# A change to a kernel

A Trainium2 kernel in raw Bass. Each change is traced through the code before it is run; then its result is given, and at the end why.

## The inputs

From the reference program:

~~~python
kernel_name = 'mk_perceiver_d2_seqx_r8_e2c65c'
~~~

The reference program's inputs, by name, type and shape:

~~~text
x: float32 [4, 128, 128]
ctx_1024: float32 [4, 2048, 128]
L0_xattn_Wq: float32 [128, 128]
L0_xattn_bq: float32 [128]
L0_xattn_Wk: float32 [128, 128]
L0_xattn_bk: float32 [128]
L0_xattn_Wv: float32 [128, 128]
L0_xattn_bv: float32 [128]
L0_xattn_Wo: float32 [128, 128]
L0_xattn_bo: float32 [128]
L0_attn_W_in: float32 [128, 512]
L0_attn_conv_w: float32 [256, 1, 4]
L0_attn_conv_b: float32 [256]
L0_attn_W_x: float32 [256, 40]
L0_attn_W_dt: float32 [8, 256]
L0_attn_b_dt: float32 [256]
L0_attn_A_log: float32 [256, 16]
L0_attn_D: float32 [256]
L0_attn_W_out: float32 [256, 128]
L0_ffn_w_gate: float32 [512, 128]
L0_ffn_w_up: float32 [512, 128]
L0_ffn_w_down: float32 [128, 512]
L1_xattn_Wg: float32 [128, 128]
L1_xattn_bg: float32 [128]
L1_xattn_Wo: float32 [128, 128]
L1_xattn_bo: float32 [128]
L1_attn_w_qkv: float32 [384, 128]
L1_attn_w_proj: float32 [128, 128]
L1_attn_b_proj: float32 [128]
L1_attn_rel_bias_table: float32 [32, 16]
L1_ffn_W1: float32 [512, 128]
L1_ffn_b1: float32 [512]
L1_ffn_W2: float32 [128, 512]
L1_ffn_b2: float32 [128]
~~~

## The kernel

This version passes the check below. Parts that the changes do not touch are left out, as marked.

~~~python
from contextlib import ExitStack
import concourse.bass as bass
from concourse import mybir
ALU = mybir.AluOpType
ACT = mybir.ActivationFunctionType
F32 = mybir.dt.float32
BF16 = mybir.dt.bfloat16
AX = mybir.AxisListType.X
P = 128
NB = 4
D = 128
T = NB * P
NH, HD = 16, 8
HG = 4
NG = NH // HG
KEYS = 2048
NC = KEYS // P
DH = 2
NS = 16
DTR = 8
CONV = 4
INNER = 512
IC = INNER // P
NDA = 4
NBUCKET = 32
EPS = 1e-5
REGION = 15104
HIGHEST = 3.4e38
ROUND = 12582912.0
INV255 = 1.0 / 255.0
INV127 = 1.0 / 127.0
BC = 2 * NS
DBC = 3 * BC + DTR
EARLY = [("x", T), ("ident", P), ("wqT", D), ("wkT", D), ("wvT", D)]
COLS = [("bq", 1), ("bk", 1), ("bv", 1), ("head_mask", HG), ("conv_b", DH), ("b_dt", DH), ("d_skip", DH),
        ("a_log", DH * NS), ("b1", IC), ("bg", 1), ("one_hot", BC), ("woT", D), ("head_rows", D)]
LATE = [("w_in", 4 * P), ("w_x", DH * DBC), ("w_dt", DH * P), ("w_out", DH * D), ("w_gateT", INNER),
        ("w_upT", INNER), ("w_downT", INNER), ("w1T", INNER), ("w2T", INNER), ("wgT", D), ("wo1", D),
        ("wqkvT", 3 * D), ("w_projT", D), ("bias_table", NH), ("bias_hot", 2 * P)]
ROWS = ["bo0", "bo1", "b_proj", "b2"]
LAG = 2
INVERSE, INVERSE_T, VALUES, SCALE, PROJECT, ADD, RSTD, NORM, TURN = 6, 7, 8, 9, 10, 11, 11, 12, 13
def due(t, stage):
    b = (t - stage) // NG
    return b if (t - stage) % NG == 0 and 0 <= b < NB else None
WEIGHTS = 9
LAST_TURN, LAST_QK = 2, 6
CHANNELS = {17: [(0, 0)], 18: [(0, 1)], 23: [(0, "gates"), (1, "gates")], 25: [(1, 0), (1, 1)]}
FILLS = {"early_in": 20, "bc_parts": 16, "hidden": 12, "hidden_rest": 12, "swiglu_out": 4}
SSM_GROUPS = [(0, 2, [(0, 0), (0, 2 * P)], (1, 0)), (2, 3, [(2, 0), (2, P)], (2, 2 * P)),
              (3, 4, [(3, 0), (5, 0)], (4, 0))]
def places(fields):
    at, out = 0, {}
    for name, width in fields:
        out[name] = (at, at + width)
        at += width
    return out, at
def two_layers(nc, early, cols, late, rows, ctx_T, taps, ctx, out):
    st = ExitStack()
    with st:
        def sb(name, shape, dt=F32):
            return st.enter_context(nc.sbuf_tensor(name, shape, dt))
        def sem(name):
            return st.enter_context(nc.semaphore(name))
# ... lines 65 to 71 left out
        def E(name):
            return early_sb[:, ea[name][0]:ea[name][1]]
        def C(name, i=0, n=1):
            return cols_sb[:, co[name][0] + i:co[name][0] + i + n]
        def L(name):
            return late_sb[:, la[name][0]:la[name][1]]
        def row(name):
            return rows_sb[:, ROWS.index(name), :]
        ident = E("ident")
        ctx_T_sb = sb("ctx_T_sb", [P, NB, NC, P])
        ctx_sb = sb("ctx_sb", [P, NB, NC, D])
        bias_vec = sb("bias_vec", [NH, 2 * P])
        REL = 2 * P - 1
        bias_dram = nc.dram_tensor("bias_scratch", (NH, P * (REL + 2)), F32)
        X = [E("x").rearrange("p (b d) -> p b d", b=NB)]
# ... lines 87 to 97 left out
        ident_b = sb("ident_b", [P, P], BF16)
        one_hot_b = sb("one_hot_b", [P, BC], BF16)
        v_T = sb("v_T", [P, P])
        k_groups = sb("k_groups", [P, NG, T])
# ... lines 102 to 111 left out
        def turn(branch, shape, dt=F32, at=None):
            size = 1
            for n in shape:
                size *= n
            words = size if dt == F32 else size // 2
            at = used.get(branch, 0) if at is None else at
            used[branch] = at + words
            assert used[branch] <= REGION, (branch, used[branch])
            flat = region[:, at:at + words]
            if dt != F32:
                flat = flat.bitcast(dt)
            if len(shape) == 1:
                return flat
            names = "abcdef"[:len(shape)]
            return flat.rearrange(f"p ({' '.join(names)}) -> p {' '.join(names)}", **dict(zip(names, shape)))
        decay = turn("ssm", [NDA, T])
        wz = turn("heads", [2, HG, NG, HG, HD], at=used["ssm"])
        u = turn("ssm", [DH, T])
        gate = turn("ssm", [DH, T])
        bc_parts = sb("bc_parts", [3 * BC, T], BF16)
        delta = turn("ssm", [DH, T])
        du = turn("ssm", [DH, T])
        a_neg = sb("a_neg", [P, DH, NS])
        loop_at = used["ssm"]
        w_tap = turn("ssm", [CONV, DH * P])
        xn_pad = turn("ssm", [NB, CONV - 1 + P])
        used["ssm"] = loop_at + 4 * T
        sp = turn("ssm", [DH, 3, T])
        bc_rest = turn("ssm", [T])
        dt_low = turn("ssm", [T])
        state = turn("ssm", [3, T], at=loop_at)
        c_sb = turn("ssm", [2, T])
        read = turn("ssm", [3, T])
        skip = turn("skip", [DH, P], at=loop_at + 12 * T)
        y2 = turn("ssm", [DH, T])
        w_red = sb("w_red", [P, 5])
        w_scale = sb("w_scale", [P, 5])
        w_inv = sb("w_inv", [P, 5])
        w_tmp = sb("w_tmp", [P, INNER])
        q_heads = turn("heads", [HG, T], at=8960)
        probs_T = turn("heads", [2 * NG, HG, P])
        w_names = ["w_gateT", "w_upT", "w_downT", "w1T", "w2T"]
        wq = [sb(f"wq_{n}", [P, INNER], BF16) for n in w_names]
        w_pair = sb("w_pair", [2, 1])
        w_diag = sb("w_diag", [2, 2])
        q_abs = sb("q_abs", [P, NB])
        q_step = sb("q_step", [P, NB])
        q_inv = sb("q_inv", [P, NB])
        q_mul = sb("q_mul", [P, NB])
        q_gate = sb("q_gate", [P, NB])
        q_up = sb("q_up", [P, NB])
        q_rnd = turn("swiglu", [NB, D])
        xq = sb("xq", [P, NB, D], BF16)
        xq_T = sb("xq_T", [P, T], BF16)
        sw = turn("swiglu", [NB, INNER])
# ... lines 167 to 169 left out
        h_inv = sb("h_inv", [P, NB])
        h_mul = sb("h_mul", [P, NB])
        h_out = sb("h_out", [P, NB])
        h_rnd = turn("swiglu", [NB, INNER])
        hq = turn("swiglu", [NB, INNER], BF16)
        hq_T = turn("swiglu", [NB, IC, P], BF16)
# ... lines 176 to 186 left out
        mix_T = turn("gated", [2, P])
        g_T = turn("gated", [T])
        rel_bias = turn("gated", [NH, P])
        ext = sb("ext", [P, 2, 2, IC])
        ext_row = sb("ext_row", [2 * IC, 2])
        ext_diag = sb("ext_diag", [2 * IC, 2, 2 * IC])
        rng = sb("rng", [P, 2, 2])
        zs = sb("zs", [P, 2, 8])
        t1 = turn("mlp", [NB, D])
        t2 = turn("mlp", [NB, D])
        h_T = turn("mlp", [IC, T])
        h_r1 = turn("mlp", [IC, T])
        h_r2 = turn("mlp", [IC, T])
        h_q = turn("mlp", [IC, T], BF16)
        bank = [st.enter_context(nc.psum_tensor(f"bank{i}", [P, 512], F32)) for i in range(8)]
        def turned_xn(n, b):
            at = bank[[7 - b % 2 * 4, 6 if b else 7, 5 + b % 2, 7 if b == 3 else b][n]]
            return at[:, 3 * P:4 * P] if n == 1 else at[:, b * P:b * P + P]
        def turned_xq(b):
            return bank[0 if b % 2 else 7][:, 0:P // 2].bitcast(BF16)
        def kv_bank(v, i):
            return bank[4 if v == 0 and i == 1 else 6]
        def v_tok_at(v):
            return bank[6 if v else 4][:, 2 * P:3 * P]
        def turned_xq8(half):
            return bank[6 + half][:, 0:P].bitcast(BF16)
        names = """taps_in early_in cols_in late_in rows_in bias_out bias_in stored consts ones_set eps_set act_step dve_step
            pool_step w_red w_diag w_all w_scaled w_quant bias_vec bias_sb ln_mv ln_rstd xn xnT xnT_sb x_ready
            xb_ready q_ps q_heads wz kv_ps k_first k_sb vT_sb v_tok_ps v_ps v_sb scores neg_max probs probs_T_ps
            probs_T_sb pv inv_sum invT_ps invT_sb spread_ps o_sb attn proj gates_ps conv_ps w_tap u gate_sb dbc_ps
            bc_hi bc_parts dt_sb dt_ps sp_abs sp_exp delta du du_rest skip a_neg pads k_pads b_ps c_ps c_sb
            decay drive state read y y2 out_ps q_mul q_rnd h_mul h_rnd xq q_gate xqT xqT_sb gate_ps up_ps silu
            hid hq hqT hqT_sb down g_ps g_sb g_scores c_gate_ps c_gate row_max shift p2 p2T p2T_sb mix mix_sb
            fin ext ext_ps ext_diag rng z_inv z_out xq8 xq8T xq8T_sb hid_ps hid_sb h_round h_q down8""".split()
        S = {n: sem("s_" + n) for n in names}
        ctx_T_in = [sem(f"s_ctx_T_in{b}") for b in range(NB)]
        ctx_T_rest_in = sem("s_ctx_T_rest_in")
        ctx_in = [sem(f"s_ctx_in{b}") for b in range(NB)]
        def done(ins, name):
            return ins.then_inc(S[name], 1)
        block = st.enter_context(nc.Block())
        @block.sync
        def _(sp_):
            sp_.dma_start(early_sb[:, :], early).then_inc(S["early_in"], 16)
            for half, here in ((slice(0, NC // 2), ctx_T_in[0]), (slice(NC // 2, NC), ctx_T_rest_in)):
                sp_.dma_start(ctx_T_sb[:, 0, half, :], ctx_T[0][:, half, :]).then_inc(here, 16)
            sp_.dma_start(cols_sb[:, :], cols).then_inc(S["cols_in"], 16)
# ... lines 234 to 241 left out
            sp_.wait_ge(S["bias_sb"], 1)
            sp_.wait_ge(S["state"], 2)
            skewed = bass.AP(bias_dram, 0, [[P * (REL + 2), NH], [REL + 2, P], [1, REL]])
            sp_.dma_start(skewed, bias_vec[:, None, 0:REL].to_broadcast([NH, P, REL])).then_inc(S["bias_out"], 16)
            sp_.wait_ge(S["bias_out"], 16)
            sp_.wait_ge(S["x_ready"], 3 * NB)
# ... lines 248 to 254 left out
        def _(pool):
            steps = [0]
            def link(ins):
                done(ins, "pool_step")
                steps[0] += 1
                pool.wait_ge(S["pool_step"], steps[0])
# ... lines 261 to 263 left out
            done(pool.memset(xn_pad[:, :, 0:CONV - 1], 0.0), "pads")
            done(pool.memset(decay[:, :, 0:T:P], 0.0), "pads")
            pool.wait_ge(S["early_in"], 16)
            for i, name in enumerate(("wkT", "wvT")):
# ... lines 268 to 270 left out
            def add_bias(i, name):
                pool.wait_ge(S["rows_in"], 16)
                if i:
                    pool.wait_ge(S["x_ready"], NB * i)
                else:
                    pool.wait_ge(S["early_in"], 16)
                done(pool.tensor_tensor(xb[:, :, :], X[i], row(name)[:, None, :].to_broadcast([P, NB, D]), ALU.add),
                     "xb_ready")
# ... lines 279 to 284 left out
            def quantise_weight(i):
                top_q = 1.0 if i < 3 else 127.0
                if i:
                    pool.wait_ge(S["w_quant"], i)
                link(pool.tensor_scalar(w_tmp[:, :], L(w_names[i]), w_inv[:, i:i + 1], ROUND, ALU.mult, ALU.add))
                link(pool.tensor_scalar(w_tmp[:, :], w_tmp[:, :], -ROUND, top_q, ALU.add, ALU.min))
                done(pool.tensor_scalar(wq[i][:, :], w_tmp[:, :], -top_q, None, ALU.max), "w_quant")
            for i in range(3):
                quantise_weight(i)
            pool.wait_ge(S["delta"], DH)
            pool.wait_ge(S["u"], DH * len(SSM_GROUPS))
            done(pool.tensor_tensor(du[:, 1, :], delta[:, 1, :], u[:, 1, :], ALU.mult), "du_rest")
            for k in range(NS * DH):
                n = k // DH
                pool.wait_ge(S["state"], k + 1)
                pool.wait_ge(S["c_sb"], n + 1)
                if k >= 3:
                    pool.wait_ge(S["y"], k - 2)
                done(pool.tensor_tensor(read[:, k % 3, :], state[:, k % 3, :], c_sb[:, n % 2, :], ALU.mult), "read")
# ... lines 304 to 309 left out
        def _(act):
            steps = [0]
            def link(ins):
                done(ins, "act_step")
                steps[0] += 1
                act.wait_ge(S["act_step"], steps[0])
            def rsqrt_var(i, b):
                act.wait_ge(S["ln_mv"], NB * i + b + 1)
                link(act.activation(lnv[:, b:b + 1], mv[:, b, 1:2], ACT.Ln, bias=eps_col[:, :]))
                done(act.activation(rstd[:, b:b + 1], lnv[:, b:b + 1], ACT.Exp, scale=-0.5), "ln_rstd")
            def copy_xn_T(n, b):
                act.wait_ge(S["xnT"], NB * n + b + 1)
                dst = xn_pad[:, b, CONV - 1:] if n == 1 else xn_T[:, b * P:b * P + P]
                if n == 1:
                    act.wait_ge(S["pads"], 2)
                done(act.activation(dst, turned_xn(n, b), ACT.Copy), "xnT_sb")
            def keys(v):
                act.wait_ge(S["kv_ps"], 2 * v + 2 if v else 1)
                act.wait_ge(S["k_pads"], 1)
                for g in range(NG):
                    rows = slice(32 * g, 32 * g + 32)
                    ins = act.activation(k_groups[rows, g, v * P:v * P + P], bank[6][rows, 0:P], ACT.Identity,
                                         bias=C("bk")[rows, :])
                    if v == 0 and g < NG - 1:
                        done(ins, "k_first")
                done(ins, "k_sb")
            def values(v):
                act.wait_ge(S["kv_ps"], 2 * v + 2)
                done(act.activation(v_T[:, :], kv_bank(v, 1)[:, P:2 * P], ACT.Identity, bias=C("bv")), "vT_sb")
            def channel_inputs(i):
                b0, b1, conv_at, _ = SSM_GROUPS[i]
                n = (b1 - b0) * P
                for hf in range(DH):
                    shared = conv_at[0][0] == conv_at[1][0]
                    act.wait_ge(S["conv_ps"], DH * i + (DH if shared else hf + 1))
                    at, col = conv_at[hf]
                    done(act.activation(u[:, hf, b0 * P:b1 * P], bank[at][:, col:col + n], ACT.Silu,
                                        bias=C("conv_b", hf)), "u")
            def gates(i):
                b0, b1, _, (gate_bank, at) = SSM_GROUPS[i]
                n = (b1 - b0) * P
                act.wait_ge(S["gates_ps"], i + 1)
                done(act.activation(gate[:, :, b0 * P:b1 * P],
                                    bank[gate_bank][:, at:at + DH * n].rearrange("p (h t) -> p h t", h=DH),
                                    ACT.Silu), "gate_sb")
            def self_keys(b):
                act.wait_ge(S["kv_ps"], 2 * NB + 1 + b // (NB - 1))
                for g in range(NG):
                    rows = slice(32 * g, 32 * g + 32)
                    ins = act.activation(k_groups[rows, g, b * P:b * P + P], bank[6][rows, b * P:b * P + P], ACT.Copy)
                done(ins, "k_sb")
            def attention(ph):
                for t in range(NG * (NB - 1) + TURN + 1):
# ... lines 363 to 383 left out
                    if due(t, VALUES) is not None:
                        v = ph * NB + due(t, VALUES)
                        act.wait_ge(S["pv"], v + 1)
                        if v >= 1:
                            act.wait_ge(S["attn"], v)
                        done(act.activation(o_T[:, :], bank[5][:, 0:P], ACT.Copy), "o_sb")
                    if due(t, RSTD) is not None:
                        rsqrt_var(1 if ph == 0 else 5, due(t, RSTD))
                        if ph == 0 and due(t, RSTD) == NB - 1:
                            act.preload_act_table_set("silu_and_others")
                    if ph == 0 and due(t, TURN) is not None:
                        copy_xn_T(1, due(t, TURN))
                    if ph == 1 and t in (1, 4, LAST_QK + 1):
                        self_keys((1, 4, LAST_QK + 1).index(t) + 1)
                    if ph == 1 and t == LAST_TURN:
                        copy_xn_T(3, NB - 1)
# ... lines 400 to 411 left out
            copy_xn_T(0, 3)
            done(act.activation(one_hot_b[:, :], C("one_hot", 0, BC), ACT.Copy), "consts")
            done(act.activation(ident_b[:, :], ident, ACT.Copy), "consts")
            a_rates = a_neg[:, :, :].rearrange("p a n -> p (a n)")
            link(act.activation(a_rates, C("a_log", 0, DH * NS), ACT.Exp))
            done(act.activation(a_rates, a_rates, ACT.Copy, scale=-1.0), "a_neg")
            attention(0)
            channel_inputs(0)
# ... lines 420 to 424 left out
            for hf in range(DH):
                done(act.activation(skip[:, hf, :], ident, ACT.Copy, scale=C("d_skip", hf)), "skip")
            act.wait_ge(S["dbc_ps"], 1)
            done(act.activation(dt_low[96:96 + DTR, :], bank[6][96:96 + DTR, :], ACT.Copy), "dt_sb")
            done(act.activation(bc_parts[:, :], bank[6][0:3 * BC, :], ACT.Copy), "bc_hi")
            act.preload_act_table_set("natural_log_exp_and_others")
            for hf in range(DH):
                act.wait_ge(S["dt_ps"], hf + 1)
                done(act.activation(sp[:, hf, 0, :], bank[4 + hf][:, :], ACT.Abs, bias=C("b_dt", hf)), "sp_abs")
            for hf in range(DH):
                act.wait_ge(S["sp_abs"], hf + 1)
                link(act.activation(sp[:, hf, 2, :], sp[:, hf, 0, :], ACT.Exp, scale=-1.0))
                done(act.activation(sp[:, hf, 1, :], sp[:, hf, 2, :], ACT.Ln, bias=1.0), "sp_exp")
            def copy_c(n):
                act.wait_ge(S["c_ps"], n + 1)
                if n >= 2:
                    act.wait_ge(S["read"], DH * (n - 1))
                done(act.activation(c_sb[:, n % 2, :], bank[2][:, :], ACT.Copy), "c_sb")
            act.wait_ge(S["a_neg"], 1)
            for k in range(NS * DH):
                n, hf = k // DH, k % DH
                if hf == 0 and n:
                    copy_c(n)
                if n == 0:
                    act.wait_ge(S["delta"], hf + 1)
                if k >= NDA:
                    act.wait_ge(S["state"], k - NDA + 1)
                dst = decay[:, k % NDA, :].rearrange("p (b t) -> p b t", b=NB)[:, :, 1:]
                src = delta[:, hf, :].rearrange("p (b t) -> p b t", b=NB)[:, :, 1:]
                done(act.activation(dst, src, ACT.Exp, scale=a_neg[:, hf, n:n + 1]), "decay")
                if k == 0:
                    copy_c(0)
            for b in range(NB):
                rsqrt_var(2, b)
            act.preload_act_table_set("silu_and_others")
            for b in range(NB):
                act.wait_ge(S["q_mul"], b // 2 + 1)
                done(act.activation(q_rnd[:, b, :], xn[:, b, :], ACT.Identity, scale=q_mul[:, b:b + 1],
                                    bias=round_col[:, :]), "q_rnd")
            def copy_xq_T(b):
                act.wait_ge(S["xqT"], b + 1)
                done(act.activation(xq_T[:, b * P:b * P + P], turned_xq(b), ACT.Copy), "xqT_sb")
            def silu(b):
                act.wait_ge(S["q_gate"], 1)
                act.wait_ge(S["gate_ps"], b + 1)
                done(act.activation(sw[:, b, :], bank[1 + b % 2][:, :], ACT.Silu, scale=q_gate[:, b:b + 1]), "silu")
            def round_hidden(b):
                act.wait_ge(S["h_mul"], b // 2 + 1)
                done(act.activation(h_rnd[:, b, :], hid[:, b, :], ACT.Identity, scale=h_mul[:, b:b + 1],
                                    bias=round_col[:, :]), "h_rnd")
            def copy_hq_T(b):
                act.wait_ge(S["hqT"], b + 1)
                done(act.activation(hq_T[:, b].rearrange("p c t -> p (c t)"),
                                    bank[5 + b % 2][:, 0:256].bitcast(BF16), ACT.Copy), "hqT_sb")
            copy_xq_T(0)
            copy_xq_T(1)
            silu(0)
            silu(1)
            copy_xq_T(2)
            copy_xq_T(3)
            silu(2)
            silu(3)
            act.preload_act_table_set("natural_log_exp_and_others")
            round_hidden(0)
# ... lines 489 to 495 left out
            def copy_g(b):
                act.wait_ge(S["g_ps"], b + 1)
                done(act.activation(g_T[:, b * P:b * P + P], bank[4 + b % 2][:, b * P:b * P + P], ACT.Copy),
                     "g_sb")
            rsqrt_var(3, 0)
# ... lines 501 to 511 left out
            def copy_mix(b):
                act.wait_ge(S["mix"], 4 * (b + 1))
                if b >= 2:
                    act.wait_ge(S["fin"], b - 1)
                done(act.activation(mix_T[:, b % 2, :], bank[6][:, (b % 2) * P:(b % 2) * P + P], ACT.Copy), "mix_sb")
# ... lines 517 to 547 left out
        def _(dve):
            steps = [0]
            def link(ins):
                done(ins, "dve_step")
                steps[0] += 1
                dve.wait_ge(S["dve_step"], steps[0])
            def mark(ins):
                done(ins, "dve_step")
                steps[0] += 1
                return steps[0]
            def after(step):
                dve.wait_ge(S["dve_step"], step)
            def moments(i, b):
                if i:
                    dve.wait_ge(S["x_ready"], NB * (i - 1) + b + 1)
                link(dve.bn_stats(stats[:, b, :], X[i][:, b, :]))
                done(dve.bn_aggr(mv[:, b, :], stats[:, b, :]), "ln_mv")
            def normed(i, b):
                dve.wait_ge(S["ln_rstd"], NB * i + b + 1)
                done(dve.tensor_scalar(xn[:, b, :], X[i][:, b, :], mv[:, b, 0:1], rstd[:, b:b + 1],
                                       ALU.subtract, ALU.mult), "xn")
            def place_values(b, src):
                src = src.rearrange("p (g j d) -> p g j d", g=NG, j=HG)
                for j in range(HG):
                    ins = dve.tensor_copy(v_heads[:, b, j, :, j, :], src[:, :, j, :])
                return ins
            def keys_values(v):
                dve.wait_ge(S["v_tok_ps"], v + 1)
                done(place_values(v, v_tok_at(v)), "v_sb")
            def reduce_weight(i):
                dve.wait_ge(S["late_in"], 16)
                done(dve.tensor_reduce(w_red[:, i:i + 1], L(w_names[i]), AX, ALU.add if i < 3 else ALU.max,
                                       apply_absolute_value=True), "w_red")
            def weight_sums():
                dve.wait_ge(S["bias_vec"], 1)
                done(dve.tensor_copy(bias_vec[:, :], bank[6][0:NH, 2 * P:4 * P]), "bias_sb")
                link(dve.tensor_reduce(w_pair[:, :], bank[6][0:2, P:2 * P], AX, ALU.max))
                link(dve.tensor_scalar(w_scale[:, 0:3], bank[6][:, 0:3], 1.0 / (INNER * D), 1e-5, ALU.mult, ALU.max))
                done(dve.tensor_scalar(w_diag[:, :], ident[0:2, 0:2], w_pair[:, 0:1], None, ALU.mult), "w_diag")
            def weight_inverses():
                dve.wait_ge(S["w_all"], 1)
                link(dve.tensor_scalar(w_scale[:, 3:5], bank[6][:, 8:10], INV127, 1e-8, ALU.mult, ALU.max))
                done(dve.reciprocal(w_inv[:, :], w_scale[:, :]), "w_scaled")
            def queries(ph, b):
                dve.wait_ge(S["q_ps"], (2 if b else 1) if ph == 0 else 3 + b // (NB - 1))
                dve.wait_ge(S["cols_in"], 16)
                cols = slice(b * P, b * P + P)
                for j in range(HG):
                    if ph == 0:
                        ins = dve.tensor_scalar(q_heads[:, j, cols], bank[5][:, cols], C("bq"), C("head_mask", j),
                                                ALU.add, ALU.mult)
                    else:
                        ins = dve.tensor_scalar(q_heads[:, j, cols], bank[5][:, cols], C("head_mask", j), None,
                                                ALU.mult)
                done(ins, "q_heads")
            def token_extremes(b):
                dve.wait_ge(S["xn"], 5 * NB + b + 1)
                dve.tensor_reduce(ext[:, 0, 0, b:b + 1], xn[:, b, :], AX, ALU.max)
                done(dve.tensor_reduce(ext[:, 0, 1, b:b + 1], xn[:, b, :], AX, ALU.min, negate=True), "ext")
# ... lines 607 to 683 left out
            def range_of_all(i):
                dve.wait_ge(S["ext_ps"], 2 * i + 1)
                link(dve.tensor_reduce(ext_row[:, i:i + 1], bank[7][0:2 * IC, 384:512], AX, ALU.max))
                done(dve.tensor_scalar(ext_diag[:, i, :], ident[0:2 * IC, 0:2 * IC], ext_row[:, i:i + 1], None,
                                       ALU.mult), "ext_diag")
                dve.wait_ge(S["ext_ps"], 2 * i + 2)
                link(dve.tensor_reduce(rng[:, i, :], bank[7][:, 256:256 + 2 * IC].rearrange("p (m c) -> p m c", m=2),
                                       AX, ALU.max))
            def affine_step(i):
                z = zs[:, i, :]
                link(dve.tensor_scalar(z[:, 6:7], rng[:, i, 0:1], rng[:, i, 1:2], INV255, ALU.add, ALU.mult))
                link(dve.tensor_scalar(z[:, 0:1], z[:, 6:7], 1e-8, None, ALU.max))
                done(dve.reciprocal(z[:, 1:2], z[:, 0:1]), "z_inv")
                dve.wait_ge(S["z_inv"], i + 1)
            def affine_bounds(i, w):
                z = zs[:, i, :]
                at = mark(dve.tensor_scalar(z[:, 7:8], rng[:, i, 1:2], z[:, 1:2], ROUND, ALU.mult, ALU.add))
                done(dve.tensor_tensor(z[:, 5:6], z[:, 0:1], w_scale[:, w:w + 1], ALU.mult), "z_out")
                after(at)
                link(dve.tensor_scalar(z[:, 2:3], z[:, 7:8], ROUND, ROUND + 255.0, ALU.max, ALU.min))
                link(dve.tensor_scalar(z[:, 3:4], z[:, 2:3], -1.0, 2.0 * ROUND, ALU.mult, ALU.add))
                link(dve.tensor_scalar(z[:, 4:5], z[:, 3:4], 255.0, None, ALU.add))
            done(dve.memset(eps_col[:, :], EPS), "eps_set")
# ... lines 707 to 719 left out
            dve.wait_ge(S["bc_hi"], 1)
            for rest, end in ((bank[6], 2 * BC), (bc_rest, BC)):
                link(dve.tensor_tensor(bc_rest[0:end, :], rest[0:end, :], bc_parts[0:end, :], ALU.subtract))
                done(dve.tensor_copy(bc_parts[0:end, :], bc_rest[0:end, :]), "bc_parts")
                dve.wait_ge(S["bc_parts"], 1 if end > BC else 2)
            for hf in range(DH):
                dve.wait_ge(S["sp_abs"], hf + 1)
                ins = dve.tensor_scalar(du[:, hf, :], bank[4 + hf][:, :], C("b_dt", hf), 0.0, ALU.add, ALU.max)
            link(ins)
            def steps_of(hf):
                dve.wait_ge(S["sp_exp"], hf + 1)
                done(dve.tensor_tensor(delta[:, hf, :], du[:, hf, :], sp[:, hf, 1, :], ALU.add), "delta")
                dve.wait_ge(S["delta"], hf + 1)
                if hf == 0:
                    dve.wait_ge(S["u"], DH * (len(SSM_GROUPS) - 1) + 1)
                    done(dve.tensor_tensor(du[:, 0, :], delta[:, 0, :], u[:, 0, :], ALU.mult), "du")
            def drive(k):
                n, hf = k // DH, k % DH
                dve.wait_ge(S["b_ps"], n + 1)
                if k >= 3:
                    dve.wait_ge(S["state"], k - 2)
                done(dve.tensor_tensor(bank[3 + k % 3][:, :], du[:, hf, :], bank[n % 2][:, :], ALU.mult), "drive")
            steps_of(0)
            steps_of(1)
            dve.wait_ge(S["du"], 1)
            drive(0)
            for k in range(NS * DH):
                if k == 1:
                    dve.wait_ge(S["du_rest"], 1)
                    drive(1)
                if k and k + 1 < NS * DH:
                    drive(k + 1)
                dve.wait_ge(S["drive"], k + 1)
                dve.wait_ge(S["decay"], k + 1)
                if k >= 3:
                    dve.wait_ge(S["read"], k - 2)
                done(dve.tensor_tensor_scan(state[:, k % 3, :], decay[:, k % NDA, :], bank[3 + k % 3][:, :], 0.0,
                                            ALU.mult, ALU.add), "state")
            dve.wait_ge(S["gate_sb"], len(SSM_GROUPS))
            for hf in range(DH):
                dve.wait_ge(S["y"], DH * (NS - 1) + hf + 1)
                done(dve.tensor_tensor(y2[:, hf, :], bank[6 + hf][:, :], gate[:, hf, :], ALU.mult), "y2")
            for b in range(NB):
                dve.wait_ge(S["out_ps"], b + 1)
                done(dve.tensor_tensor(X[2][:, b, :], bank[b][:, 0:P], X[1][:, b, :], ALU.add), "x_ready")
                moments(2, b)
            def token_steps(src, size, step, inv, mul, pair, ready, between=()):
                cols = slice(2 * pair, 2 * pair + 2)
# ... lines 768 to 779 left out
                after(at)
                done(dve.tensor_scalar(mul[:, cols], inv[:, cols], 127.0, None, ALU.mult), ready)
            normed(2, 0)
            normed(2, 1)
            dve.wait_ge(S["xn"], 2 * NB + 2)
            token_steps(xn, q_abs, q_step, q_inv, q_mul, 0, "q_mul",
                        [lambda: normed(2, 2), lambda: normed(2, 3)])
            dve.wait_ge(S["xn"], 3 * NB)
            token_steps(xn, q_abs, q_step, q_inv, q_mul, 1, "q_mul")
            dve.wait_ge(S["w_scaled"], 1)
            done(dve.tensor_scalar(q_gate[:, :], q_step[:, :], w_scale[:, 0:1], INV127, ALU.mult, ALU.mult), "q_gate")
            link(dve.tensor_scalar(q_up[:, :], q_step[:, :], w_scale[:, 1:2], INV127, ALU.mult, ALU.mult))
            for b in range(NB):
                dve.wait_ge(S["q_rnd"], b + 1)
                done(dve.tensor_scalar(xq[:, b, :], q_rnd[:, b, :], -ROUND, None, ALU.add), "xq")
            def hidden(b):
                dve.wait_ge(S["silu"], b + 1)
                dve.wait_ge(S["up_ps"], b + 1)
                done(dve.scalar_tensor_tensor(hid[:, b, :], bank[3 + b % 2][:, :], q_up[:, b:b + 1], sw[:, b, :],
                                              ALU.mult, ALU.mult), "hid")
            def rounded(b):
                dve.wait_ge(S["h_rnd"], b + 1)
                done(dve.tensor_scalar(hq[:, b, :], h_rnd[:, b, :], -ROUND, None, ALU.add), "hq")
            hidden(0)
            hidden(1)
            dve.wait_ge(S["hid"], 2)
            token_steps(hid, h_abs, h_step, h_inv, h_mul, 0, "h_mul", [lambda: hidden(2)])
            hidden(3)
            dve.wait_ge(S["hid"], NB)
            token_steps(hid, h_abs, h_step, h_inv, h_mul, 1, "h_mul", [lambda: rounded(0), lambda: rounded(1)])
            link(dve.tensor_scalar(h_out[:, :], h_step[:, :], w_scale[:, 2:3], INV127, ALU.mult, ALU.mult))
            rounded(2)
# ... lines 812 to 820 left out
            def maximum(b, g):
                dve.wait_ge(S["g_scores"], 4 * b + g + 1)
                done(dve.tensor_reduce(row_max[:, b, g:g + 1], bank[g][:, :], AX, ALU.max), "row_max")
            def shifts(b):
                dve.wait_ge(S["row_max"], 4 * b + 4)
                link(dve.tensor_reduce(top[:, b:b + 1], row_max[:, b, :], AX, ALU.max))
                link(dve.tensor_tensor(top_c[:, b:b + 1], top[:, b:b + 1], c_gate[:, b:b + 1], ALU.add))
                done(dve.tensor_tensor(shift[:, b:b + 1], c_gate[:, b:b + 1], top_c[:, b:b + 1], ALU.subtract), "shift")
            def finish_gated(b):
                dve.wait_ge(S["p2"], 4 * b + 4)
                link(dve.tensor_reduce(sums[:, b:b + 1], part_sum[:, b, :], AX, ALU.add))
                link(dve.reciprocal(inv[:, b:b + 1], sums[:, b:b + 1]))
                dve.wait_ge(S["fin"], b + 1)
                dve.wait_ge(S["xb_ready"], 2)
                done(dve.scalar_tensor_tensor(X[4][:, b, :], bank[7][:, 128 + (b % 2) * P:256 + (b % 2) * P],
                                              inv[:, b:b + 1], xb[:, b, :], ALU.mult, ALU.add), "x_ready")
# ... lines 837 to 886 left out
            def clip(c):
                if c == last:
                    after(rounded_at)
                else:
                    dve.wait_ge(S["h_round"], c + 1)
                return mark(dve.tensor_scalar(h_r2[:, c, :], h_r1[:, c, :], zs[:, 1, 3:4], zs[:, 1, 4:5],
                                              ALU.max, ALU.min))
# ... lines 894 to 907 left out
        def _(pe):
            def mm(dst, lhsT, rhs, start=True, stop=True):
                return pe.matmul(dst, lhsT, rhs, start=start, stop=stop)
# ... lines 911 to 925 left out
            def keep_warm(n, at):
                for _ in range(n):
                    mm(bank[at][:, 0:2 * P], ones[:, :].bitcast(BF16)[:, 0:P], ones[:, :].bitcast(BF16))
            def keys_values(v, i):
                if v >= 2:
                    pe.wait_ge(S["v_sb"], v)
                elif v == 1:
                    pe.wait_ge(S["k_sb"], 1)
                for j in range(HG):
                    pe.wait_ge(ctx_T_rest_in if v == 0 and j >= HG // 2 else ctx_T_in[v], 16)
                    for g in range(NG):
                        ins = mm(kv_bank(v, i)[32 * g:32 * g + 32, i * P:i * P + P],
                                 wz[:, i, j, g].rearrange("p k d -> p (k d)"),
                                 ctx_T_sb[:, v, NG * j + g, :], j == 0, j == HG - 1)
                done(ins, "kv_ps")
            def turn_values(v):
                pe.wait_ge(S["k_sb"], v + 1)
                pe.wait_ge(S["vT_sb"], v + 1)
                done(pe.transpose(v_tok_at(v), v_T[:, :], ident), "v_tok_ps")
            def weight_sums():
                pe.wait_ge(S["v_sb"], NB)
                pe.wait_ge(S["late_in"], 16)
                pe.wait_ge(S["ones_set"], 1)
                pe.wait_ge(S["w_red"], 5)
                mm(bank[6][:, 0:3], ones[:, :], w_red[:, 0:3])
                pe.transpose(bank[6][0:2, P:2 * P], w_red[:, 3:5], ident)
                done(mm(bank[6][0:NH, 2 * P:4 * P], L("bias_table")[0:NBUCKET, :], L("bias_hot")[0:NBUCKET, :]), "bias_vec")
            def spread_maxima():
                pe.wait_ge(S["w_diag"], 1)
                done(mm(bank[6][:, 8:10], ones[0:2, :], w_diag[:, :]), "w_all")
# ... lines 956 to 971 left out
            def self_queries_keys(b0, b1):
                cols = slice(b0 * P, b1 * P)
                pe.wait_ge(S["xnT_sb"], 3 * NB + b1)
                if b0:
                    pe.wait_ge(S["q_heads"], NB + b0)
                    pe.wait_ge(S["k_sb"], NB + b0)
                done(mm(bank[5][:, cols], L("wqkvT")[:, 0:D], xn_T[:, cols]), "q_ps")
                done(mm(bank[6][:, cols], L("wqkvT")[:, D:2 * D], xn_T[:, cols]), "kv_ps")
            def self_values():
                pe.wait_ge(S["xnT_sb"], 4 * NB)
                for b in range(NB):
                    ins = mm(bank[7][:, b * P:b * P + P], xn_T[:, b * P:b * P + P], L("wqkvT")[:, 2 * D:3 * D])
                done(ins, "v_ps")
            def attention(ph):
                w_o = C("woT", 0, D) if ph == 0 else L("w_projT")
                for t in range(NG * (NB - 1) + TURN + 1):
# ... lines 988 to 1035 left out
                    if due(t, VALUES) is not None:
# ... lines 1037 to 1050 left out
                        done(mm(bank[7][:, P:2 * P], C("head_rows", 0, D)[0:NH, :], inv_T[:, :]), "spread_ps")
                    if ph == 0 and due(t, TURN) is not None:
                        turn_xn(1, 1, due(t, TURN))
                    if ph == 0:
# ... lines 1055 to 1060 left out
                    if ph == 1 and t == LAST_TURN + 1:
                        self_values()
                    if due(t, PROJECT) is not None:
                        v = ph * NB + due(t, PROJECT)
                        pe.wait_ge(S["attn"], v + 1)
# ... lines 1066 to 1081 left out
                channels(2, part)
            for i, (b0, b1, _, _) in enumerate(SSM_GROUPS):
                cols = slice(b0 * P, b1 * P)
                for hf in range(DH):
                    pe.wait_ge(S["u"], DH * i + hf + 1)
                    ins = mm(bank[6][0:DBC, cols], L("w_x")[:, hf * DBC:(hf + 1) * DBC], u[:, hf, cols],
                             hf == 0, hf == DH - 1)
            done(ins, "dbc_ps")
            pe.wait_ge(S["dt_sb"], 1)
            for hf in range(DH):
                done(mm(bank[4 + hf][:, :], L("w_dt")[96:96 + DTR, hf * P:hf * P + P], dt_low[96:96 + DTR, :]), "dt_ps")
            keep_warm(FILLS["bc_parts"], 7)
            pe.wait_ge(S["bc_parts"], 2)
            pe.wait_ge(S["consts"], 2)
            def spread(n):
                if n >= 2:
                    pe.wait_ge(S["drive"], DH * (n - 1))
                else:
                    pe.wait_ge(S["gate_sb"], len(SSM_GROUPS))
                done(mm(bank[n % 2][:, :], one_hot_b[0:3 * BC, n:n + 1].to_broadcast([3 * BC, P]), bc_parts[:, :]),
                     "b_ps")
                if n >= 1:
                    pe.wait_ge(S["c_sb"], n)
                done(mm(bank[2][:, :], one_hot_b[0:3 * BC, NS + n:NS + n + 1].to_broadcast([3 * BC, P]),
                        bc_parts[:, :]), "c_ps")
            spread(0)
            spread(1)
            pe.wait_ge(S["skip"], DH)
            for hf in range(DH):
                mm(bank[6 + hf][:, :], skip[:, hf, :], u[:, hf, :], True, False)
            for k in range(NS * DH):
                n, hf = k // DH, k % DH
                if hf == 0 and n + 2 < NS:
                    spread(n + 2)
                pe.wait_ge(S["read"], k + 1)
                done(mm(bank[6 + hf][:, :], ident, read[:, k % 3, :], False, n == NS - 1), "y")
            for hf in range(DH):
                pe.wait_ge(S["y2"], hf + 1)
                for b in range(NB):
                    ins = mm(bank[b][:, 0:P], y2[:, hf, b * P:b * P + P],
                             L("w_out")[:, hf * D:hf * D + D], hf == 0, hf == DH - 1)
                    if hf == DH - 1:
                        done(ins, "out_ps")
            def turn_xq(b):
                pe.wait_ge(S["xq"], b + 1)
                if b >= 2:
                    pe.wait_ge(S["xqT_sb"], b - 1)
                done(pe.transpose(turned_xq(b), xq[:, b, :], ident_b[:, :]), "xqT")
            def gate_up(b):
                pe.wait_ge(S["w_quant"], 2)
                pe.wait_ge(S["xqT_sb"], b + 1)
                if b >= 2:
                    pe.wait_ge(S["silu"], b - 1)
                done(mm(bank[1 + b % 2][:, :], xq_T[:, b * P:b * P + P], wq[0][:, :]), "gate_ps")
                if b >= 2:
                    pe.wait_ge(S["hid"], b - 1)
                done(mm(bank[3 + b % 2][:, :], xq_T[:, b * P:b * P + P], wq[1][:, :]), "up_ps")
            def turn_hidden(b):
                pe.wait_ge(S["hq"], b + 1)
                if b >= 2:
                    pe.wait_ge(S["hqT_sb"], b - 1)
                turned_h = bank[5 + b % 2][:, 0:256].bitcast(BF16)
                for c in range(IC):
                    ins = pe.transpose(turned_h[:, c * P:c * P + P], hq[:, b, c * P:c * P + P], ident_b[:, :])
                done(ins, "hqT")
            def down(b):
                pe.wait_ge(S["w_quant"], 3)
                pe.wait_ge(S["hqT_sb"], b + 1)
                if b >= 2:
                    pe.wait_ge(S["x_ready"], 2 * NB + b - 1)
                for c in range(IC):
                    ins = mm(bank[7 if b % 2 else 0][:, 0:D], hq_T[:, b, c, :], wq[2][:, c * P:c * P + P],
                             c == 0, c == IC - 1)
                done(ins, "down")
# ... lines 1156 to 1174 left out
            def gated_queries(b):
                pe.wait_ge(S["xnT_sb"], 2 * NB + b + 1)
                if b >= 2:
                    pe.wait_ge(S["g_sb"], b - 1)
                done(mm(bank[4 + b % 2][:, b * P:b * P + P], L("wgT"), xn_T[:, b * P:b * P + P]), "g_ps")
            def gated_scores(b, g):
                if b >= 1:
                    pe.wait_ge(S["p2"], 4 * (b - 1) + g + 1)
                done(mm(bank[g][:, :], g_T[:, b * P:b * P + P],
                        ctx_T_sb[:, b, 4 * g:4 * g + 4, :].rearrange("p c k -> p (c k)")), "g_scores")
            def mix(b, g):
                w = 4 * b + g
                pe.wait_ge(ctx_in[b], 16)
                pe.wait_ge(S["p2T_sb"], w + 1)
                if g == 0 and b >= 1:
                    pe.wait_ge(S["mix_sb"], b)
                for c in range(4):
                    ins = mm(bank[6][:, (b % 2) * P:(b % 2) * P + P], ctx_sb[:, b, HG * c + g, :], p2_T[:, w % 4, c, :],
                             g == 0 and c == 0, g == 3 and c == 3)
                done(ins, "mix")
            def project_mix(b):
                pe.wait_ge(S["mix_sb"], b + 1)
                if b >= 1:
                    pe.wait_ge(S["x_ready"], 3 * NB + b)
                else:
                    pe.wait_ge(S["c_gate"], 1)
                done(mm(bank[7][:, 128 + (b % 2) * P:256 + (b % 2) * P], mix_T[:, b % 2, :], L("wo1")), "fin")
# ... lines 1202 to 1239 left out
            def extremes(i):
                pe.wait_ge(S["ext"], NB + i)
                done(pe.transpose(bank[7][0:2 * IC, 384:512], ext[:, i, :, :].rearrange("p m c -> p (m c)"), ident),
                     "ext_ps")
                pe.wait_ge(S["ext_diag"], i + 1)
                done(mm(bank[7][:, 256:256 + 2 * IC], ones[0:2 * IC, :], ext_diag[:, i, :]), "ext_ps")
# ... lines 1246 to 1263 left out
def buckets():
    import math
    import numpy as np
    half, exact, far = NBUCKET // 2, NBUCKET // 4, 128
    rel = np.arange(2 * P) - (P - 1)
    dist = np.abs(rel)
    large = exact + (np.log(np.maximum(dist, 1).astype(np.float32) / np.float32(exact)) / np.float32(math.log(far / exact))
                     * np.float32(half - exact)).astype(np.int32)
    b = (rel > 0) * half + np.where(dist < exact, dist, np.minimum(large, half - 1))
    hot = np.zeros((P, 2 * P), np.float32)
    hot[b, np.arange(2 * P)] = 1.0
    return hot
# ... lines 1276 to 1278 left out
    def rows_of(m, at=0):
        out = np.zeros((P, m.shape[1]), np.float32)
        out[at:at + m.shape[0]] = m
        return out
    def by_chunk(m):
        return m.reshape(-1, P, m.shape[1]).transpose(1, 0, 2).reshape(P, -1)
    def col(v):
        return v.reshape(-1, P).T
# ... lines 1287 to 1295 left out
    w_x = a["L0_attn_W_x"]
    w_x = np.concatenate([w_x[:, DTR:]] * 3 + [w_x[:, :DTR]], 1)
# ... lines 1298 to 1320 left out
def kernel(**inputs):
    import concourse.bacc as bacc
    from concourse.bass_utils import run_bass_kernel_spmd
    arrays = packed(inputs)
    nc = bacc.Bacc("TRN2", target_bir_lowering=False, num_devices=1)
    args = [nc.dram_tensor(n, a.shape, mybir.dt.from_np(a.dtype), kind="ExternalInput").ap() for n, a in arrays.items()]
    out = nc.dram_tensor("out", (NB, P, D), F32, kind="ExternalOutput").ap()
    two_layers(nc, *args, out)
    r = run_bass_kernel_spmd(nc, [arrays], core_ids=[0])
    return r.results[0]["out"]
~~~

## The check

Each version is built for the chip and then run in the instruction-level simulator with its race detector on. The run must end, and the outputs must be finite and agree with the reference within bounds. A version can fail by a data race, a semaphore race, a deadlock, NaN or inf, wrong values, a read of memory that it has not written, or a refusal by the build. The simulator fills memory that was never written with NaN and refuses most reads of bytes that still belong to an earlier tile.

## Change 1, to the kernel above

~~~diff
--- before.py
+++ after.py
@@ -43,6 +43,7 @@
 def due(t, stage):
     b = (t - stage) // NG
     return b if (t - stage) % NG == 0 and 0 <= b < NB else None
+BY_PE = tuple(range(3, NS, 2))
 WEIGHTS = 9
 LAST_TURN, LAST_QK = 2, 6
 CHANNELS = {17: [(0, 0)], 18: [(0, 1)], 23: [(0, "gates"), (1, "gates")], 25: [(1, 0), (1, 1)]}
@@ -144,6 +145,9 @@
         read = turn("ssm", [3, T])
         skip = turn("skip", [DH, P], at=loop_at + 12 * T)
         y2 = turn("ssm", [DH, T])
+        du_T = turn("ssm", [NB, DH, P])
+        du_B = turn("ssm", [NB, DH, P])
+        b_tok = sb("b_tok", [P, NB, NS])
         w_red = sb("w_red", [P, 5])
         w_scale = sb("w_scale", [P, 5])
         w_inv = sb("w_inv", [P, 5])
@@ -199,6 +203,12 @@
         h_r2 = turn("mlp", [IC, T])
         h_q = turn("mlp", [IC, T], BF16)
         bank = [st.enter_context(nc.psum_tensor(f"bank{i}", [P, 512], F32)) for i in range(8)]
+        def spread_bank(n):
+            return 1 if n == 1 else 0
+        def drives_before(k):
+            return k - DH * sum(n < k // DH for n in BY_PE)
+        def spreads_before(n):
+            return n - sum(m < n for m in BY_PE)
         def turned_xn(n, b):
             at = bank[[7 - b % 2 * 4, 6 if b else 7, 5 + b % 2, 7 if b == 3 else b][n]]
             return at[:, 3 * P:4 * P] if n == 1 else at[:, b * P:b * P + P]
@@ -215,7 +225,7 @@
             xb_ready q_ps q_heads wz kv_ps k_first k_sb vT_sb v_tok_ps v_ps v_sb scores neg_max probs probs_T_ps
             probs_T_sb pv inv_sum invT_ps invT_sb spread_ps o_sb attn proj gates_ps conv_ps w_tap u gate_sb dbc_ps
             bc_hi bc_parts dt_sb dt_ps sp_abs sp_exp delta du du_rest skip a_neg pads k_pads b_ps c_ps c_sb
-            decay drive state read y y2 out_ps q_mul q_rnd h_mul h_rnd xq q_gate xqT xqT_sb gate_ps up_ps silu
+            decay drive drive_pe b_tok_ps b_tok duT duT_sb du_B state read y y2 out_ps q_mul q_rnd h_mul h_rnd xq q_gate xqT xqT_sb gate_ps up_ps silu
             hid hq hqT hqT_sb down g_ps g_sb g_scores c_gate_ps c_gate row_max shift p2 p2T p2T_sb mix mix_sb
             fin ext ext_ps ext_diag rng z_inv z_out xq8 xq8T xq8T_sb hid_ps hid_sb h_round h_q down8""".split()
         S = {n: sem("s_" + n) for n in names}
@@ -440,6 +450,21 @@
                 if n >= 2:
                     act.wait_ge(S["read"], DH * (n - 1))
                 done(act.activation(c_sb[:, n % 2, :], bank[2][:, :], ACT.Copy), "c_sb")
+            def copy_du_T(hf):
+                act.wait_ge(S["duT"], hf + 1)
+                done(act.activation(du_T[:, :, hf, :], bank[1][:, :].rearrange("p (b c) -> p b c", b=NB), ACT.Copy),
+                     "duT_sb")
+            def scale_du(n):
+                i = BY_PE.index(n)
+                if i:
+                    act.wait_ge(S["drive_pe"], DH * i)
+                else:
+                    act.wait_ge(S["b_tok"], 1)
+                    act.wait_ge(S["duT_sb"], DH)
+                for b in range(NB):
+                    ins = act.activation(du_B[:, b].rearrange("p h c -> p (h c)"), du_T[:, b].rearrange("p h c -> p (h c)"),
+                                         ACT.Copy, scale=b_tok[:, b, n:n + 1])
+                done(ins, "du_B")
             act.wait_ge(S["a_neg"], 1)
             for k in range(NS * DH):
                 n, hf = k // DH, k % DH
@@ -454,6 +479,13 @@
                 done(act.activation(dst, src, ACT.Exp, scale=a_neg[:, hf, n:n + 1]), "decay")
                 if k == 0:
                     copy_c(0)
+                    act.wait_ge(S["b_tok_ps"], 1)
+                    done(act.activation(b_tok[:, :, :].rearrange("p b n -> p (b n)"), bank[5][:, 0:NB * NS], ACT.Copy),
+                         "b_tok")
+                if k in (3, 4):
+                    copy_du_T(k - 3)
+                if hf == DH - 1 and n + 1 in BY_PE:
+                    scale_du(n + 1)
             for b in range(NB):
                 rsqrt_var(2, b)
             act.preload_act_table_set("silu_and_others")
@@ -735,10 +767,12 @@
                     done(dve.tensor_tensor(du[:, 0, :], delta[:, 0, :], u[:, 0, :], ALU.mult), "du")
             def drive(k):
                 n, hf = k // DH, k % DH
-                dve.wait_ge(S["b_ps"], n + 1)
+                dve.wait_ge(S["b_ps"], spreads_before(n) + 1)
                 if k >= 3:
                     dve.wait_ge(S["state"], k - 2)
-                done(dve.tensor_tensor(bank[3 + k % 3][:, :], du[:, hf, :], bank[n % 2][:, :], ALU.mult), "drive")
+                if k == 2:
+                    dve.wait_ge(S["b_tok"], 1)
+                done(dve.tensor_tensor(bank[3 + k % 3][:, :], du[:, hf, :], bank[spread_bank(n)][:, :], ALU.mult), "drive")
             steps_of(0)
             steps_of(1)
             dve.wait_ge(S["du"], 1)
@@ -747,9 +781,12 @@
                 if k == 1:
                     dve.wait_ge(S["du_rest"], 1)
                     drive(1)
-                if k and k + 1 < NS * DH:
+                if k and k + 1 < NS * DH and (k + 1) // DH not in BY_PE:
                     drive(k + 1)
-                dve.wait_ge(S["drive"], k + 1)
+                if k // DH in BY_PE:
+                    dve.wait_ge(S["drive_pe"], DH * BY_PE.index(k // DH) + k % DH + 1)
+                else:
+                    dve.wait_ge(S["drive"], drives_before(k) + 1)
                 dve.wait_ge(S["decay"], k + 1)
                 if k >= 3:
                     dve.wait_ge(S["read"], k - 2)
@@ -1094,17 +1131,43 @@
             pe.wait_ge(S["bc_parts"], 2)
             pe.wait_ge(S["consts"], 2)
             def spread(n):
-                if n >= 2:
-                    pe.wait_ge(S["drive"], DH * (n - 1))
+                if n == 2:
+                    pe.wait_ge(S["drive"], DH)
+                elif n > 2:
+                    pe.wait_ge(S["drive"], drives_before(DH * n))
                 else:
                     pe.wait_ge(S["gate_sb"], len(SSM_GROUPS))
-                done(mm(bank[n % 2][:, :], one_hot_b[0:3 * BC, n:n + 1].to_broadcast([3 * BC, P]), bc_parts[:, :]),
-                     "b_ps")
+                if n not in BY_PE:
+                    done(mm(bank[spread_bank(n)][:, :], one_hot_b[0:3 * BC, n:n + 1].to_broadcast([3 * BC, P]),
+                            bc_parts[:, :]), "b_ps")
                 if n >= 1:
                     pe.wait_ge(S["c_sb"], n)
                 done(mm(bank[2][:, :], one_hot_b[0:3 * BC, NS + n:NS + n + 1].to_broadcast([3 * BC, P]),
                         bc_parts[:, :]), "c_ps")
+            def tokens_of_b():
+                pe.wait_ge(S["delta"], 1)
+                for b in range(NB):
+                    for hf in range(DH):
+                        ins = mm(bank[5][:, b * NS:b * NS + NS], u[:, hf, b * P:b * P + P],
+                                 L("w_x")[:, hf * DBC:hf * DBC + NS], hf == 0, hf == DH - 1)
+                done(ins, "b_tok_ps")
+            def turn_du(hf):
+                if hf:
+                    pe.wait_ge(S["duT_sb"], hf)
+                else:
+                    pe.wait_ge(S["drive"], 2 * DH)
+                for b in range(NB):
+                    ins = pe.transpose(bank[1][:, b * P:b * P + P], du[:, hf, b * P:b * P + P], ident)
+                done(ins, "duT")
+            def drive(k):
+                n, hf = k // DH, k % DH
+                pe.wait_ge(S["du_B"], BY_PE.index(n) + 1)
+                pe.wait_ge(S["state"], k - 2)
+                for b in range(NB):
+                    ins = pe.transpose(bank[3 + k % 3][:, b * P:b * P + P], du_B[:, b, hf, :], ident)
+                done(ins, "drive_pe")
             spread(0)
+            tokens_of_b()
             spread(1)
             pe.wait_ge(S["skip"], DH)
             for hf in range(DH):
@@ -1113,6 +1176,10 @@
                 n, hf = k // DH, k % DH
                 if hf == 0 and n + 2 < NS:
                     spread(n + 2)
+                if k in (2, 3):
+                    turn_du(k - 2)
+                if (k + 3) // DH in BY_PE:
+                    drive(k + 3)
                 pe.wait_ge(S["read"], k + 1)
                 done(mm(bank[6 + hf][:, :], ident, read[:, k % 3, :], False, n == NS - 1), "y")
             for hf in range(DH):
~~~

### Trace

**Step 1. Hunks in order.**
- `BY_PE` = (3, 5, 7, 9, 11, 13, 15), the n whose drive moves to the tensor engine.
- New `du_T` and `du_B` in `region`, and `b_tok` as its own SBUF tensor of 256 bytes per partition.
- Helpers `spread_bank`, `drives_before`, `spreads_before`.
- Six semaphores: drive_pe, b_tok_ps, b_tok, duT, duT_sb, du_B.
- Scalar engine: `copy_du_T`, `scale_du`, a copy of bank 5 into `b_tok`, and calls inside the k loop.
- Vector engine: renumbered waits in `drive`, skipped drives, `drive_pe` waits before scans.
- Tensor engine: `spread` rewritten; `tokens_of_b`, `turn_du` and `drive` added, the last two called inside the k loop.

**Step 2. Region addresses, in words.** decay 0–2048, u to 3072, gate to 4096, delta to 5120, du to 6144, so `loop_at` = 6144. sp is 8192–11264, bc_rest to 11776, dt_low to 12288. state restarts at 6144, c_sb ends at 8704, read at 10240. skip is 12288–12544. y2 is 10240–11264, du_T 11264–12288, du_B 12288–13312. The limit is 15104, so the assertion in `turn` holds.

**Step 3. Can du_T or du_B overwrite live data?** du_T covers bc_rest and dt_low; du_B covers skip. `copy_du_T` waits on duT, which the tensor engine raises in `turn_du`, after its dt_low and skip matmuls. The Trainium skill's TensorE page says matmuls start and end in program order, so those reads are over. bc_rest is last used by the vector engine before `bc_parts` reaches 2, and `turn_du(0)` also waits on later vector-engine drives. `scale_du(3)` waits for both duT_sb counts. No live data is hit.

**Step 4. Bank 5 for `tokens_of_b`.** It held the dt result of hf=1. Readers are the vector engine's `du` loop and the scalar engine's Abs. `pe.wait_ge(S["delta"], 1)` follows `link(ins)` on that loop. It also follows sp_exp of hf=0, an instruction behind both Abs instructions in the scalar queue, which the PSUM page calls strict FIFO. Each of the four groups starts at hf=0 and stops at hf=1 before the next starts, so a cleared bit does not hit an open sum. The operand `L("w_x")[:, hf*DBC : +NS]` is the B columns, because `w_x[:, DTR:]` comes first in the packing. The vector engine's first rewrite of bank 5 is drive(2), which has `if k == 2: dve.wait_ge(S["b_tok"], 1)`. Ordered.

**Step 5. Counts.** `drives_before(8)` = 8 − 2 = 6, so scan 8 waits for 7 drives: 0–5 and then 8. Correct. `spreads_before(4)` = 3, so b_ps ≥ 4, from n = 0, 1, 2, 4. Correct. The last tensor-engine drive, k=31, waits drive_pe ≥ 2·6+1+1 = 14, the total of seven n by two. The drive for k=6 goes to bank 3 after `state` ≥ 4, so scan 3 has finished with that bank. These numbers agree.

**Step 6. Does each engine get through the first trips?** The semaphores involved are c_sb, c_ps, duT and drive.

Scalar engine:
- k=0: decay 0, `copy_c(0)` (c_ps ≥ 1 from `spread(0)`), then the b_tok copy (from `tokens_of_b`). c_sb = 1.
- k=1: decay 1.
- k=2: `copy_c(1)`, needing c_ps ≥ 2 from `spread(1)`; then decay 2. c_sb = 2.
- k=3: decay 3, then `if k in (3, 4): copy_du_T(k - 3)`, that is `copy_du_T(0)`, with `act.wait_ge(S["duT"], hf + 1)`: duT ≥ 1.
- k=4: `copy_c(2)` at the top of the body, raising c_sb to 3.

Tensor engine:
- Before the loop: `spread(0)`, `tokens_of_b()`, `spread(1)` (c_sb ≥ 1), skip matmuls.
- k=0: `spread(2)` waits drive ≥ 2 and c_sb ≥ 2, both reachable; then read ≥ 1.
- k=1: read ≥ 2.
- k=2 (n=1, hf=0): `spread(3)` first, and after it `turn_du(0)`.

**Step 7. What does `spread(3)` wait for?** First `pe.wait_ge(S["drive"], drives_before(DH * n))`: `drives_before(6)` = 6. The vector engine issues drive(5) at the top of its trip k=4, ahead of scan 4. That needs scan 3, whose decay count of 4 the scalar engine supplies before it reaches `copy_du_T(0)`. It also needs b_ps ≥ 3, from `spread(2)`. So this wait is met.

Next, n=3 is in `BY_PE`, so the b_ps matmul is skipped. The unchanged lines remain outside that condition: `if n >= 1: pe.wait_ge(S["c_sb"], n)`. For n=3 this is c_sb ≥ 3.

**Step 8. Who can raise c_sb to 3?** Only `copy_c` increments it in the printed code, once per n. The third call is `copy_c(2)` in the scalar engine's trip k=4. That queue stands at the end of trip k=3, waiting for duT ≥ 1. The only line raising duT is `done(ins, "duT")` in `turn_du`, whose first call is behind `spread(3)` in the tensor engine's trip k=2.

The circle is: scalar engine in `copy_du_T(0)` waits for `turn_du(0)`; tensor engine in `spread(3)` waits for `copy_c(2)`, which stands behind `copy_du_T(0)`. Is there an escape through another trip numbering? `copy_c(n)` runs at k = 2n, and `spread(n + 2)` at k = 2n, so `spread(3)` is at tensor-engine k=2 and `copy_c(2)` at scalar-engine k=4. Both are fixed in program order. No schedule breaks the circle.

**Step 9. Effect on the other engines.** The vector engine stops at scan 4, as decay 5 comes from the scalar engine's trip k=4. The GPSIMD engine then waits for `state` ≥ 5. Everything stands still, and `out` is never written.

**Step 10. Remaining places, briefly.** Bank 1: `turn_du(0)` waits drive ≥ 4, so drives 2 and 3 have read `spread(1)`; `turn_du(1)` waits duT_sb ≥ 1. `scale_du(n)` for later n waits drive_pe ≥ 2i, covering the previous reads of du_B. The operands of the transposes are fp32 SBUF into fp32 PSUM with 128 columns each, and the identity is fp32. No build refusal or race shows before the stop. The SBUF growth of 256 bytes is small.

**Step 11. Weighing.** Buffers, banks and drive counts hold. The circle between `copy_du_T(0)` and `spread(3)` is certain on every schedule, and nothing met earlier fails. The forecast is a hang in the state loop, at about the third trip.

Verdict before the run: it deadlocks (chance of passing: 3 in 100).

### Result

The version deadlocked.

~~~text
DeadlockException: Deadlock detected!
simulate(): machine quiescent with 28 timeline(s) still parked — deadlock:
  core 0 I-1287: parked on SemWait { wait: SyncWait { sync_type: semaphore, id: 173, ant_name: Some("s_decay"), wait_mode: sem_ge_imm, wait_value: Some(5), wait_reg: None }, receive_overhead_ns: 11 }
  core 0 I-143: parked on SemWait { wait: SyncWait { sync_type: semaphore, id: 181, ant_name: Some("s_state"), wait_mode: sem_ge_imm, wait_value: Some(5), wait_reg: None }, receive_overhead_ns: 8 }
  core 0 I-2771: parked on SemWait { wait: SyncWait { sync_type: semaphore, id: 172, ant_name: Some("s_c_sb"), wait_mode: sem_ge_imm, wait_value: Some(3), wait_reg: None }, receive_overhead_ns: 29 }
  core 0 I-525: parked on SemWait { wait: SyncWait { sync_type: semaphore, id: 178, ant_name: Some("s_duT"), wait_mode: sem_ge_imm, wait_value: Some(1), wait_reg: None }, receive_overhead_ns: 8 }
[cut]
~~~

## Trying a fix

Steps 6 to 8 found this fault. `s_duT` at 1 is `copy_du_T(0)`, `s_c_sb` at 3 is `spread(3)`; `s_decay` at 5 is scan 4 and `s_state` at 5 the GPSIMD read behind it. The list is cut. `turn_du` must go ahead of `spread`.

~~~diff
--- before.py
+++ after.py
@@ -1175,8 +1175,8 @@
             for k in range(NS * DH):
                 n, hf = k // DH, k % DH
+                if k in (2, 3):
+                    turn_du(k - 2)
                 if hf == 0 and n + 2 < NS:
                     spread(n + 2)
-                if k in (2, 3):
-                    turn_du(k - 2)
                 if (k + 3) // DH in BY_PE:
                     drive(k + 3)
~~~

`turn_du(0)` needs only drive ≥ 4, and drive(3) comes before scan 2. The scalar engine then passes `copy_du_T(0)`, and `copy_c(2)` releases `spread(3)`. `turn_du(1)` at k=3 frees the second copy, so `scale_du(3)` and drive(6) follow. Later trips and bank reuse also count out, up to drive_pe = 14. Bank 1 is free after drive 4. What remains is a fault hidden in code never reached, such as layout or a tracked race. Chance of passing: 88 in 100.

The patched version passed the check.

The run confirms that the reordered loop ends with values in bounds; the patched version was not run on a chip. The patch cures the circle, adds no wait and keeps all of the change. "must go ahead of `spread`" overstates: `copy_du_T` in trips k=4 and k=5 would also break it by the waits printed, though no run tested that. "Bank 1 is free after drive 4" should read the fourth drive, drive(3).

## Why change 1 failed

The rule comes from the code: two in-order streams hang when each waits for an increment that stands behind the other's wait. Before the change, `copy_c(n)` asked the tensor engine directly only for the c_ps of `spread(n)`, which stands ahead of every tensor-engine wait for that copy. Its other wait, for `read` from n = 2 on, reaches the tensor engine only through increments of earlier trips. The duT wait added the opposite demand. A chip would hang too: the Trainium skill's hang page lists an unsatisfiable set of semaphore waits as a usual cause (not run).

The trace in hindsight. The forecast was right, by the right cause. Step 8 decided it; steps 6 and 7 supplied its numbers, and step 9 foresaw where the other engines stopped.

Recounts agree: `drives_before(6)` = 6, `drives_before(8)` = 6, final drive_pe 14, du_B ending at 13312 of 15104. Step 5 gives one wait to the wrong engine: drive_pe ≥ 14 is the vector engine's wait before scan 31. The tensor-engine drive for k=31 raises that count, and itself waits for du_B and `state`. The forecast does not rest on this.

Step 4's claim that the operand holds the B columns rests partly on left-out packing lines. The patched version passed with the banks, the region overlaps and that operand as the change placed them, which bears out steps 3, 4 and 10 as far as the simulator goes.

To carry over. When a change adds a handshake between two in-order engine loops, write each engine's waits in program order for the first trips, including waits left outside a new condition, and check that the two waits do not both stand ahead of the increment the other engine needs.
